# Rescheduling the attention and expert phases of the metaformer kernel: expert-bias matmuls given a new PSUM home, filler matmuls added, several TensorE and VectorE steps reordered

A Trainium2 kernel in raw Bass, reviewed for correctness before it was run.

## The reference

~~~python
import numpy as np
import jax
import jax.numpy as jnp
def _softmax(x, axis=-1):
    return jax.nn.softmax(x, axis=axis)
def _gelu(x):
    return jax.nn.gelu(x, approximate=True)
def _silu(x):
    return jax.nn.silu(x)
def _sigmoid(x):
    return jax.nn.sigmoid(x)
def _layernorm(x, axis=-1, eps=1e-05):
    m = jnp.mean(x, axis=axis, keepdims=True)
    v = jnp.var(x, axis=axis, keepdims=True)
    return (x - m) / jnp.sqrt(v + eps)
def _scatter_add(tgt, idx, src, axis=0):
    return tgt.at[idx].add(src)
def _segment_sum(src, seg, n):
    return jax.ops.segment_sum(src, seg, n)
kernel_name = 'mk_metaformer_d1_conv_nchw256_r4_eb007f'
def setup_inputs(seed: int=0):
    np.random.seed(seed)
    _w = jnp.asarray
    def _rec_inputs():
        import jax
        import jax.numpy as jnp
        _gk = jax.random.key(seed)
        x = -0.0005207 + 1.001 * jax.random.normal(jax.random.fold_in(_gk, 1), (2, 64, 16, 16), jnp.float32)
        return x
    x = _rec_inputs()
    def _L0_conv_setup():
        import jax, jax.numpy as jnp
        import numpy as np
        NUM_HEADS = 8
        AREA = 4
        EPS = 1e-05
        def _conv1x1(x, w):
            return jnp.einsum('bchw,oc->bohw', x, w)
        def _bn(y, g, b, m, v):
            s = g / jnp.sqrt(v + EPS)
            return y * s[None, :, None, None] + (b - m * s)[None, :, None, None]
        key = jax.random.key(seed)
        ks = jax.random.split(key, 16)
        B, C, H, W = (2, 64, 16, 16)
        d = {}
        d['x'] = jax.random.normal(ks[0], (B, C, H, W), jnp.float32)
        d['w_qk'] = jax.random.normal(ks[1], (2 * C, C), jnp.float32) * 0.06
        d['g_qk'] = jax.random.uniform(ks[2], (2 * C,), jnp.float32, 0.5, 1.5)
        d['b_qk'] = jax.random.normal(ks[3], (2 * C,), jnp.float32) * 0.1
        d['m_qk'] = jax.random.normal(ks[4], (2 * C,), jnp.float32) * 0.1
        d['v_qk'] = jax.random.uniform(ks[5], (2 * C,), jnp.float32, 0.5, 1.5)
        d['w_v'] = jax.random.normal(ks[6], (C, C), jnp.float32) * 0.06
        d['g_v'] = jax.random.uniform(ks[7], (C,), jnp.float32, 0.5, 1.5)
        d['b_v'] = jax.random.normal(ks[8], (C,), jnp.float32) * 0.1
        d['m_v'] = jax.random.normal(ks[9], (C,), jnp.float32) * 0.1
        d['v_v'] = jax.random.uniform(ks[10], (C,), jnp.float32, 0.5, 1.5)
        d['w_p'] = jax.random.normal(ks[11], (C, C), jnp.float32) * 0.06
        d['g_p'] = jax.random.uniform(ks[12], (C,), jnp.float32, 0.5, 1.5)
        d['b_p'] = jax.random.normal(ks[13], (C,), jnp.float32) * 0.1
        d['m_p'] = jax.random.normal(ks[14], (C,), jnp.float32) * 0.1
        d['v_p'] = jax.random.uniform(ks[15], (C,), jnp.float32, 0.5, 1.5)
        return d
    _L0_conv_all = _L0_conv_setup()
    _L0_conv_in = {k: v for k, v in _L0_conv_all.items() if k in ('w_qk', 'g_qk', 'b_qk', 'm_qk', 'v_qk', 'w_v', 'g_v', 'b_v', 'm_v', 'v_v', 'w_p', 'g_p', 'b_p', 'm_p', 'v_p')}
    del _L0_conv_all
    def _L0_ffn_setup():
        import jax, jax.numpy as jnp
        import numpy as np
        TOP_K = 2
        LN_EPS = 1e-05
        key = jax.random.key(seed)
        ks = jax.random.split(key, 8)
        B, S, D, E, H = (16, 256, 64, 8, 256)
        x = jax.random.normal(ks[0], (B, S, D), dtype=jnp.float32)
        Wr = jax.random.normal(ks[1], (D, E), dtype=jnp.float32) * 0.1
        br = jnp.zeros((E,), dtype=jnp.float32)
        ln_g = jnp.ones((E, D), dtype=jnp.float32)
        ln_b = jnp.zeros((E, D), dtype=jnp.float32)
        W1 = jax.random.normal(ks[2], (E, D, H), dtype=jnp.float32) * (1.0 / np.sqrt(D))
        b1 = jnp.zeros((E, H), dtype=jnp.float32)
        W2 = jax.random.normal(ks[3], (E, H, D), dtype=jnp.float32) * (1.0 / np.sqrt(H))
        b2 = jnp.zeros((E, D), dtype=jnp.float32)
        return {'x': x, 'Wr': Wr, 'br': br, 'ln_g': ln_g, 'ln_b': ln_b, 'W1': W1, 'b1': b1, 'W2': W2, 'b2': b2}
    _L0_ffn_all = _L0_ffn_setup()
    _L0_ffn_in = {k: v for k, v in _L0_ffn_all.items() if k in ('Wr', 'br', 'ln_g', 'ln_b', 'W1', 'b1', 'W2', 'b2')}
    del _L0_ffn_all
    return {'x': x, 'L0_conv_w_qk': _L0_conv_in['w_qk'], 'L0_conv_g_qk': _L0_conv_in['g_qk'], 'L0_conv_b_qk': _L0_conv_in['b_qk'], 'L0_conv_m_qk': _L0_conv_in['m_qk'], 'L0_conv_v_qk': _L0_conv_in['v_qk'], 'L0_conv_w_v': _L0_conv_in['w_v'], 'L0_conv_g_v': _L0_conv_in['g_v'], 'L0_conv_b_v': _L0_conv_in['b_v'], 'L0_conv_m_v': _L0_conv_in['m_v'], 'L0_conv_v_v': _L0_conv_in['v_v'], 'L0_conv_w_p': _L0_conv_in['w_p'], 'L0_conv_g_p': _L0_conv_in['g_p'], 'L0_conv_b_p': _L0_conv_in['b_p'], 'L0_conv_m_p': _L0_conv_in['m_p'], 'L0_conv_v_p': _L0_conv_in['v_p'], 'L0_ffn_Wr': _L0_ffn_in['Wr'], 'L0_ffn_br': _L0_ffn_in['br'], 'L0_ffn_ln_g': _L0_ffn_in['ln_g'], 'L0_ffn_ln_b': _L0_ffn_in['ln_b'], 'L0_ffn_W1': _L0_ffn_in['W1'], 'L0_ffn_b1': _L0_ffn_in['b1'], 'L0_ffn_W2': _L0_ffn_in['W2'], 'L0_ffn_b2': _L0_ffn_in['b2']}
def reference(x, L0_conv_w_qk, L0_conv_g_qk, L0_conv_b_qk, L0_conv_m_qk, L0_conv_v_qk, L0_conv_w_v, L0_conv_g_v, L0_conv_b_v, L0_conv_m_v, L0_conv_v_v, L0_conv_w_p, L0_conv_g_p, L0_conv_b_p, L0_conv_m_p, L0_conv_v_p, L0_ffn_Wr, L0_ffn_br, L0_ffn_ln_g, L0_ffn_ln_b, L0_ffn_W1, L0_ffn_b1, L0_ffn_W2, L0_ffn_b2):
    import jax
    import jax.numpy as jnp
    def _L0_conv_ref(x, w_qk, g_qk, b_qk, m_qk, v_qk, w_v, g_v, b_v, m_v, v_v, w_p, g_p, b_p, m_p, v_p):
        import jax, jax.numpy as jnp
        import numpy as np
        NUM_HEADS = 8
        AREA = 4
        EPS = 1e-05
        def _conv1x1(x, w):
            return jnp.einsum('bchw,oc->bohw', x, w)
        def _bn(y, g, b, m, v):
            s = g / jnp.sqrt(v + EPS)
            return y * s[None, :, None, None] + (b - m * s)[None, :, None, None]
        B, C, H, W = x.shape
        N = H * W
        hd = C // NUM_HEADS
        qk = _bn(_conv1x1(x, w_qk), g_qk, b_qk, m_qk, v_qk)
        qk = qk.reshape(B, 2 * C, N).transpose(0, 2, 1)
        vv = _bn(_conv1x1(x, w_v), g_v, b_v, m_v, v_v)
        vv = vv.reshape(B, C, N).transpose(0, 2, 1)
        Ba, Na = (B * AREA, N // AREA)
        qk = qk.reshape(Ba, Na, 2 * C)
        vv = vv.reshape(Ba, Na, C)
        q, k = (qk[..., :C], qk[..., C:])
        q = q.reshape(Ba, Na, NUM_HEADS, hd).transpose(0, 2, 3, 1)
        k = k.reshape(Ba, Na, NUM_HEADS, hd).transpose(0, 2, 3, 1)
        v = vv.reshape(Ba, Na, NUM_HEADS, hd).transpose(0, 2, 3, 1)
        scale = hd ** (-0.5)
        attn = jnp.einsum('bhdi,bhdj->bhij', q, k) * scale
        attn = jax.nn.softmax(attn, axis=-1)
        out = jnp.einsum('bhdj,bhij->bihd', v, attn)
        out = out.reshape(B, N, C).reshape(B, H, W, C).transpose(0, 3, 1, 2)
        return _bn(_conv1x1(out, w_p), g_p, b_p, m_p, v_p)
    def _L0_ffn_ref(x, Wr, br, ln_g, ln_b, W1, b1, W2, b2):
        import jax, jax.numpy as jnp
        import numpy as np
        TOP_K = 2
        LN_EPS = 1e-05
        B, S, D = x.shape
        N = B * S
        xt = x.reshape(N, D)
        logits = xt @ Wr + br
        probs = jax.nn.softmax(logits, axis=-1)
        top_p, top_idx = jax.lax.top_k(probs, TOP_K)
        weights = top_p / top_p.sum(axis=-1, keepdims=True)
        mu = xt.mean(axis=-1, keepdims=True)
        var = ((xt - mu) ** 2).mean(axis=-1, keepdims=True)
        xn = (xt - mu) * jax.lax.rsqrt(var + LN_EPS)
        xe = xn[None, :, :] * ln_g[:, None, :] + ln_b[:, None, :]
        h = jax.nn.gelu(jnp.einsum('end,edh->enh', xe, W1) + b1[:, None, :], approximate=False)
        y = jnp.einsum('enh,ehd->end', h, W2) + b2[:, None, :]
        y_tok = jnp.transpose(y, (1, 0, 2))
        sel = jnp.take_along_axis(y_tok, top_idx[:, :, None], axis=1)
        out = (weights[:, :, None] * sel).sum(axis=1)
        return out.reshape(B, S, D)
    def _gn(v, G=32, eps=1e-05):
        B_, C_, H_, W_ = v.shape
        g = v.reshape(B_, G, C_ // G, H_, W_)
        m = jnp.mean(g, axis=(2, 3, 4), keepdims=True)
        s = jnp.var(g, axis=(2, 3, 4), keepdims=True)
        return ((g - m) / jnp.sqrt(s + eps)).reshape(v.shape)
    def _ln_c(v, eps=1e-06):
        m = jnp.mean(v, axis=1, keepdims=True)
        s = jnp.var(v, axis=1, keepdims=True)
        return (v - m) / jnp.sqrt(s + eps)
    def _ln_t(v, eps=1e-05):
        m = jnp.mean(v, axis=-1, keepdims=True)
        s = jnp.var(v, axis=-1, keepdims=True)
        return (v - m) / jnp.sqrt(s + eps)
    def _to_tokens(v):
        B_, C_, H_, W_ = v.shape
        return v.reshape(B_, C_, H_ * W_).transpose(0, 2, 1)
    def _from_tokens(t, like):
        B_, C_, H_, W_ = like.shape
        return t.transpose(0, 2, 1).reshape(B_, C_, H_, W_)
    x = x + _L0_conv_ref(_ln_c(x), L0_conv_w_qk, L0_conv_g_qk, L0_conv_b_qk, L0_conv_m_qk, L0_conv_v_qk, L0_conv_w_v, L0_conv_g_v, L0_conv_b_v, L0_conv_m_v, L0_conv_v_v, L0_conv_w_p, L0_conv_g_p, L0_conv_b_p, L0_conv_m_p, L0_conv_v_p)
    t = _to_tokens(x)
    t = t + _L0_ffn_ref(_ln_t(t), L0_ffn_Wr, L0_ffn_br, L0_ffn_ln_g, L0_ffn_ln_b, L0_ffn_W1, L0_ffn_b1, L0_ffn_W2, L0_ffn_b2)
    x = _from_tokens(t, x)
    return x
_drawn_inputs = setup_inputs
def setup_inputs(seed=0):
    import zlib
    import numpy as np
    out = dict(_drawn_inputs(seed))
    spreads = {'L0_ffn_br': (0.0, 0.1),
     'L0_ffn_ln_g': (1.0, 0.2),
     'L0_ffn_ln_b': (0.0, 0.1),
     'L0_ffn_b1': (0.0, 0.1),
     'L0_ffn_b2': (0.0, 0.1)}
    factors = {'L0_conv_b_qk': 7.008,
     'L0_conv_m_qk': 15.698,
     'L0_conv_v_qk': 18.074,
     'L0_conv_g_qk': 6.104}
    for name, (base, spread) in spreads.items():
        noise = np.random.default_rng([zlib.crc32(name.encode()), seed]).standard_normal(out[name].shape)
        drawn = base * np.exp(spread * noise) if base else spread * noise
        out[name] = jnp.asarray(drawn.astype(out[name].dtype))
    for name, factor in factors.items():
        out[name] = (out[name] * factor).astype(out[name].dtype)
    return out
~~~

## The kernel before

This version passed the check below.

~~~python
from contextlib import ExitStack
import numpy as np
import concourse.bass as bass
from concourse import mybir
F32 = mybir.dt.float32
F32R = mybir.dt.float32r
BF16 = mybir.dt.bfloat16
U32 = mybir.dt.uint32
ALU = mybir.AluOpType
ACT = mybir.ActivationFunctionType
AX = mybir.AxisListType
P = 128
B, C, N = 2, 64, 256
HEADS, HD = 8, 8
AREAS = 4
T = N // AREAS
HALVES = 2
NH = N // HALVES
AH = AREAS // HALVES
HP = HEADS // 2
E, HID = 8, 256
CH = E * HID // P
CE = HID // P
EP = E // 2
EPS_BN, EPS_C, EPS_T = 1e-5, 1e-6, 1e-5
CENTER = N
MEAN_B = CENTER + P
IDENT = 0
MEAN_D = IDENT + P
HMASK = MEAN_D + 1
IOTA = HMASK + HEADS
NEGHALF = IOTA + E
QSCALE = NEGHALF + 4
FOLD = QSCALE + 8
NCONST = FOLD + C
GAMMA, BETA, MEAN, VAR = 0, 4, 8, 12
LNG = 16
LNB = LNG + E
B2 = LNB + E
B1 = B2 + EP
BR = B1 + CH
WR = BR + E
NPAR = WR + E
H_RING, G_RING = 3, 6
LAG = 2
NORM2_AT = 5
WARM = 6
def metaformer(nc, x_split, x_double, consts, params, wqkv, wproj, w1, w2, out):
    ctx = ExitStack()
    with ctx:
        def sb(name, shape, dt=F32):
            return ctx.enter_context(nc.sbuf_tensor(name, shape, dt))
        def sem(name):
            return ctx.enter_context(nc.semaphore(name))
        xs = sb("xs", [P, N + P + B])
        xd = sb("xd", [P, B, N])
        cst = sb("cst", [P, NCONST])
        par = sb("par", [P, NPAR])
        wq = sb("wq", [P, 3, P])
        wp = sb("wp", [P, B, P])
        w1s = sb("w1s", [P, E * HID])
        w2s = sb("w2s", [P, CH, C])
        warm = sb("warm", [P, 512], BF16)
        xc = sb("xc", [P, N])
        sq = sb("sq", [P, N])
        vare = sb("vare", [P, HALVES, B])
        rstd = sb("rstd", [P, HALVES, B])
        rstdw = sb("rstdw", [P, HALVES, B, C])
        xn = sb("xn", [P, N])
        kaff = sb("kaff", [P, N])
        kmask = sb("kmask", [P, AREAS, HEADS, T])
        qblk = sb("qblk", [P, AREAS, B, T])
        vblk = sb("vblk", [P, AREAS * HP, 32])
        bnv = sb("bnv", [P, 4])
        bnr = sb("bnr", [P, 4])
        bnst0 = sb("bnst0", [P, 8])
        bnms = sb("bnms", [P, 4])
        bnst = sb("bnst", [P, 8])
        ptot = sb("ptot", [P, 1])
        xt = sb("xt", [P, B, N])
        rowmax = sb("rowmax", [P, 2, HEADS])
        sdif = sb("sdif", [P, 2, HEADS, T])
        prob = sb("prob", [P, 2, HEADS * T])
        rsum = sb("rsum", [P, AREAS, HEADS])
        rz = sb("rz", [P, AREAS, HEADS])
        rzw = sb("rzw", [P, AREAS, HEADS, P // HEADS])
        probT = sb("probT", [P, 2, HP, P])
        rzs = sb("rzs", [P, HALVES, AH * P])
        on = sb("on", [P, HALVES, AH, B, T])
        x1 = sb("x1", [P, HALVES, B, NH])
        xc2 = sb("xc2", [P, HALVES, B, NH])
        sq2 = sb("sq2", [P, HALVES, B, NH])
        var2 = sb("var2", [P, HALVES, 2, B])
        rstd2 = sb("rstd2", [P, HALVES, 2, B])
        rstdw2 = sb("rstdw2", [P, HALVES, B, P])
        xn2 = sb("xn2", [P, HALVES, B * NH])
        xr = sb("xr", [P, HALVES, B * NH], F32R)
        lgs = sb("lgs", [P, HALVES, B, E])
        lg = sb("lg", [P, HALVES, B, E])
        top = sb("top", [P, HALVES, B, 8])
        topi = sb("topi", [P, HALVES, B, 8], U32)
        dif = sb("dif", [P, HALVES, B])
        th = sb("th", [P, HALVES, B])
        g12 = sb("g12", [P, HALVES, 2, B])
        eq = sb("eq", [P, HALVES, 2, B, E])
        gate = sb("gate", [P, B, E, C])
        gateT = sb("gateT", [P, HALVES, EP, B * NH])
        w1hi = sb("w1hi", [P, E * HID], F32R)
        w1lo = sb("w1lo", [P, E * HID], F32R)
        w1g = sb("w1g", [P, 2, HID])
        cb = sb("cb", [P, CH])
        hg = sb("hg", [P, G_RING, B * NH])
        yg = sb("yg", [P, 2, B * NH])
        acc = sb("acc", [P, HALVES, B * NH])
        res = sb("res", [C, HALVES, B, NH])
        tiny = sb("tiny", [P, 1])
        bank = [ctx.enter_context(nc.psum_tensor(f"bank{i}", [P, 512], F32)) for i in range(8)]
        XC = [bank[7], bank[6]]
        VARB = [bank[5], bank[4]]
        RB = [bank[3], bank[2]]
        QP = [bank[0], bank[4]]
        KP = [bank[1], bank[5]]
        VP = [bank[7], bank[6]]
        S = [bank[0], bank[1]]
        PT = [bank[2], bank[3]]
        OT = [bank[4], bank[5]]
        RZ = bank[6]
        MISC = bank[7]
        ROUT = [bank[4], bank[5]]
        GATE = [bank[4], bank[5]]
        H = [bank[0], bank[1], bank[2]]
        Y = [bank[3], bank[6]]
        FIN = [bank[4], bank[5]]
        ident = cst[:, IDENT:IDENT + P]
        (l_xs, l_cst, l_par, l_wq, l_wp, l_xd, l_w1a, l_w1b, l_w2) = (
            sem("l_" + n) for n in ("xs", "cst", "par", "wq", "wp", "xd", "w1a", "w1b", "w2"))
        stored = sem("stored")
        (p_xc, p_var, p_rb, p_q, p_k, p_v, p_pt, p_s, p_t, p_o, p_rz, p_cb, p_proj, p_xc2, p_var2,
         p_rb2, p_lg, p_gate, p_h, p_y, p_fin) = (sem("p_" + n) for n in (
            "xc", "var", "rb", "q", "k", "v", "ptot", "s", "t", "o", "rz", "cb", "proj", "xc2",
            "var2", "rb2", "lg", "gate", "h", "y", "fin"))
        (a_sq, a_q, a_v, a_p, a_pt, a_rzs, a_sq2, a_th, a_g) = (sem("a_" + n) for n in (
            "sq", "q", "v", "prob", "probT", "rzs", "sq2", "tanh", "gelu"))
        (v_xc, v_vare, v_xn, v_bn, v_kaff, v_kmask, v_ptot, v_xt, v_max, v_sub, v_sum, v_rz, v_on,
         v_x1, v_xc2, v_var2, v_xn2, v_hi, v_lo, v_lg, v_top, v_g12, v_eq, v_gate, v_gateT,
         v_cb, v_yg, v_acc, v_res, v_rstdw, v_rzw, v_rstdw2) = (sem("v_" + n) for n in (
            "xc", "vare", "xn", "bn", "kaff", "kmask", "ptot", "xt", "max", "sub", "sum", "rz",
            "on", "x1", "xc2", "var2", "xn2", "hi", "lo", "lg", "top", "g12", "eq", "gate",
            "gateT", "cb", "yg", "acc", "res", "rstdw", "rzw", "rstdw2"))
        (g_warm, g_zero, g_rstd, g_bnr, g_kmask, g_w1hi, g_w1g, g_w1lo, g_rstd2) = (
            sem("g_" + n) for n in (
                "warm", "zero", "rstd", "bnr", "kmask", "w1hi", "w1g", "w1lo", "rstd2"))
        block = ctx.enter_context(nc.Block())
        @block.sync
        def _(sp):
            sp.dma_start(xs[:, :], x_split).then_inc(l_xs, 16)
            sp.dma_start(par[:, :], params).then_inc(l_par, 16)
            sp.dma_start(cst[:, :], consts).then_inc(l_cst, 16)
            sp.dma_start(wq[:, :, :], wqkv).then_inc(l_wq, 16)
            sp.dma_start(w1s[0:C, :], w1).then_inc(l_w1a, 16)
            sp.dma_start(w1s[C:P, :], w1).then_inc(l_w1b, 16)
            sp.dma_start(wp[:, :, :], wproj).then_inc(l_wp, 16)
            sp.dma_start(xd[:, :, :], x_double).then_inc(l_xd, 16)
            sp.dma_start(w2s[:, :, :], w2).then_inc(l_w2, 16)
            for f in range(HALVES):
                sp.wait_ge(v_res, f + 1)
                sp.dma_start(out[f], res[:, f]).then_inc(stored, 16)
            sp.wait_ge(stored, 16 * HALVES)
        @block.gpsimd
        def _(pool):
            pool.memset(warm[:, :], 0.0).then_inc(g_warm, 1)
            pool.memset(qblk[:, :, :, :], 0.0).then_inc(g_zero, 1)
            pool.memset(vblk[:, :, :], 0.0).then_inc(g_zero, 1)
            pool.wait_ge(l_cst, 16)
            pool.wait_ge(v_bn, 1)
            pool.tensor_tensor(bnr[:, :], bnv[:, :], cst[:, NEGHALF:NEGHALF + 4], ALU.pow)\
                .then_inc(g_bnr, 1)
            for f in range(HALVES):
                pool.wait_ge(v_vare, f + 1)
                pool.tensor_tensor(rstd[:, f], vare[:, f], cst[:, NEGHALF:NEGHALF + B], ALU.pow)\
                    .then_inc(g_rstd, 1)
            pool.wait_ge(l_par, 16)
            pool.wait_ge(l_w1a, 16)
            pool.wait_ge(l_w1b, 16)
            def w1_hi(e):
                cols = slice(e * HID, (e + 1) * HID)
                pool.tensor_scalar(w1hi[:, cols], w1s[:, cols], par[:, LNG + e:LNG + e + 1], 1.0,
                                   ALU.mult, ALU.mult).then_inc(g_w1hi, 1)
            def w1_g(e):
                if e >= 2:
                    pool.wait_ge(g_w1lo, e - 1)
                cols = slice(e * HID, (e + 1) * HID)
                pool.tensor_scalar(w1g[:, e % 2], w1s[:, cols], par[:, LNG + e:LNG + e + 1], 1.0,
                                   ALU.mult, ALU.mult).then_inc(g_w1g, 1)
            def w1_lo(e):
                cols = slice(e * HID, (e + 1) * HID)
                pool.wait_ge(g_w1g, e + 1)
                pool.wait_ge(g_w1hi, e + 1)
                pool.tensor_tensor(w1lo[:, cols], w1g[:, e % 2], w1hi[:, cols].bitcast(F32),
                                   ALU.subtract).then_inc(g_w1lo, 1)
            def norm2(f):
                for i in range(2):
                    pool.wait_ge(v_var2, 2 * f + i + 1)
                    pool.tensor_tensor(rstd2[:, f, i], var2[:, f, i],
                                       cst[:, NEGHALF:NEGHALF + B], ALU.pow).then_inc(g_rstd2, 1)
            for a in range(1, AREAS, 2):
                pool.wait_ge(v_kaff, a // AH + 1)
                pool.tensor_tensor(
                    kmask[:, a], kaff[:, None, a * T:(a + 1) * T].broadcast_to((P, HEADS, T)),
                    cst[:, HMASK:HMASK + HEADS, None].broadcast_to((P, HEADS, T)), ALU.mult)\
                    .then_inc(g_kmask, 1)
            for e in range(E):
                w1_hi(e)
                w1_g(e)
                w1_lo(e)
                if e == NORM2_AT:
                    norm2(0)
            norm2(1)
        @block.scalar
        def _(act):
            act.wait_ge(g_warm, 1)
            act.activation(tiny[:, :], warm[:, 0:1], ACT.Exp)
            act.wait_ge(p_xc, 1)
            act.activation(sq[:, 0:NH], XC[0][:, 0:NH], ACT.Square).then_inc(a_sq, 1)
            act.wait_ge(v_xc, 1)
            act.activation(sq[:, NH:N], XC[1][:, 0:NH], ACT.Square).then_inc(a_sq, 1)
            act.wait_ge(v_bn, 5)
            act.wait_ge(g_zero, 2)
            for f in range(HALVES):
                act.wait_ge(p_q, f + 1)
                for b in range(B):
                    rows = slice(b * C, (b + 1) * C)
                    act.activation(qblk[rows, AH * f:AH * (f + 1), b, :],
                                   QP[f][rows, 0:NH].rearrange("p (a i) -> p a i", a=AH),
                                   ACT.Identity, bias=bnst[rows, 4:5], scale=bnst[rows, 0:1])\
                        .then_inc(a_q, 1)
                act.wait_ge(p_v, f + 1)
                for i in range(AH):
                    for h in range(2):
                        rows, cols = slice(h * T, (h + 1) * T), slice(16 * h, 16 * h + 16)
                        a = AH * f + i
                        act.activation(vblk[rows, HP * a:HP * (a + 1), cols],
                                       VP[f][i * T:(i + 1) * T, 0:P].rearrange("p (a c) -> p a c", c=32)[:, :, cols],
                                       ACT.Copy).then_inc(a_v, 1)
            def exp(a):
                act.wait_ge(v_sub, a + 1)
                if a >= 2:
                    act.wait_ge(p_t, a - 1)
                    act.wait_ge(v_sum, a - 1)
                act.activation(prob[:, a % 2, :], sdif[:, a % 2].rearrange("p h j -> p (h j)"),
                               ACT.Exp).then_inc(a_p, 1)
            def turned(a):
                act.wait_ge(p_t, a + 1)
                if a >= 2:
                    act.wait_ge(p_o, a - 1)
                act.activation(probT[:, a % 2].rearrange("p h i -> p (h i)"), PT[a % 2][:, :],
                               ACT.Copy).then_inc(a_pt, 1)
            def inverse_sums(f):
                act.wait_ge(p_rz, f + 1)
                act.activation(rzs[:, f, :], RZ[:, f * AH * P:(f + 1) * AH * P], ACT.Copy,
                               scale=bnst[:, 2:3]).then_inc(a_rzs, 1)
            def squares2(f):
                act.wait_ge(p_xc2, f + 1)
                act.activation(sq2[:, f].rearrange("p b n -> p (b n)"), MISC[:, 0:B * NH],
                               ACT.Square).then_inc(a_sq2, 1)
            def tanh(f):
                act.wait_ge(v_top, 5 * f + 5)
                act.activation(th[:, f, :], dif[:, f, :], ACT.Tanh, scale=0.5).then_inc(a_th, 1)
            def gelu(f, c):
                n = f * CH + c
                if n == 0:
                    act.wait_ge(v_cb, 1)
                act.wait_ge(p_h, n + 1)
                if n >= G_RING:
                    act.wait_ge(p_y, n - G_RING + 1)
                act.activation(hg[:, n % G_RING, :], H[n % H_RING][:, 0:B * NH], ACT.Gelu,
                               bias=cb[:, c:c + 1]).then_inc(a_g, 1)
            exp(0)
            exp(1)
            turned(0)
            turned(1)
            exp(2)
            inverse_sums(0)
            exp(3)
            turned(2)
            squares2(0)
            turned(3)
            inverse_sums(1)
            act.activation(tiny[:, :], warm[:, 0:1], ACT.Gelu)
            pieces = {(0, 4): lambda: tanh(0), (0, 5): lambda: squares2(1), (0, 13): lambda: tanh(1)}
            for f in range(HALVES):
                for c in range(CH):
                    if (f, c) in pieces:
                        pieces[f, c]()
                    gelu(f, c)
        @block.vector
        def _(dve):
            dve.wait_ge(l_par, 16)
            dve.tensor_scalar(bnv[:, :], par[:, VAR:VAR + 4], EPS_BN, None, ALU.add).then_inc(v_bn, 1)
            dve.wait_ge(p_xc, 2)
            dve.tensor_copy(xc[:, NH:N], XC[1][:, 0:NH]).then_inc(v_xc, 1)
            dve.wait_ge(a_sq, 1)
            dve.tensor_copy(xc[:, 0:NH], XC[0][:, 0:NH]).then_inc(v_xc, 1)
            dve.wait_ge(g_bnr, 1)
            dve.tensor_tensor(bnst0[:, 0:4], par[:, GAMMA:GAMMA + 4], bnr[:, :], ALU.mult)\
                .then_inc(v_bn, 1)
            for f in range(HALVES):
                dve.wait_ge(p_var, f + 1)
                dve.tensor_scalar(vare[:, f, :], VARB[f][:, 0:B], EPS_C, None, ALU.add)\
                    .then_inc(v_vare, 1)
            dve.wait_ge(v_bn, 2)
            dve.tensor_tensor(bnms[:, :], par[:, MEAN:MEAN + 4], bnst0[:, 0:4], ALU.mult)\
                .then_inc(v_bn, 1)
            dve.wait_ge(v_bn, 3)
            dve.tensor_tensor(bnst0[:, 4:8], par[:, BETA:BETA + 4], bnms[:, :], ALU.subtract)\
                .then_inc(v_bn, 1)
            dve.wait_ge(v_bn, 4)
            dve.wait_ge(l_cst, 16)
            dve.tensor_tensor(bnst[:, :], bnst0[:, :], cst[:, QSCALE:QSCALE + 8], ALU.mult)\
                .then_inc(v_bn, 1)
            dve.wait_ge(v_xc, 2)
            for f in range(HALVES):
                dve.wait_ge(g_rstd, f + 1)
                dve.tensor_copy(rstdw[:, f], rstd[:, f, :, None].broadcast_to((P, B, C))).then_inc(v_rstdw, 1)
            for f in range(HALVES):
                dve.wait_ge(p_rb, f + 1)
                dve.tensor_tensor(xn[:, f * NH:(f + 1) * NH], xc[:, f * NH:(f + 1) * NH],
                                  RB[f][:, 0:NH], ALU.mult).then_inc(v_xn, 1)
            dve.wait_ge(v_bn, 5)
            def k_affine(f):
                dve.wait_ge(p_k, f + 1)
                dve.tensor_scalar(kaff[:, f * NH:(f + 1) * NH], KP[f][:, 0:NH], bnst[:, 1:2],
                                  bnst[:, 5:6], ALU.mult, ALU.add).then_inc(v_kaff, 1)
            def k_masked(a):
                dve.wait_ge(v_kaff, a // AH + 1)
                dve.tensor_tensor(
                    kmask[:, a], kaff[:, None, a * T:(a + 1) * T].broadcast_to((P, HEADS, T)),
                    cst[:, HMASK:HMASK + HEADS, None].broadcast_to((P, HEADS, T)), ALU.mult)\
                    .then_inc(v_kmask, 1)
            def score_max(a):
                dve.wait_ge(p_s, a + 1)
                dve.tensor_reduce(rowmax[:, a % 2, :], S[a % 2][:, :].rearrange("p (h j) -> p h j", h=HEADS),
                                  AX.X, ALU.max).then_inc(v_max, 1)
            def score_sub(a):
                dve.wait_ge(v_max, a + 1)
                if a >= 2:
                    dve.wait_ge(a_p, a - 1)
                dve.tensor_tensor(sdif[:, a % 2], S[a % 2][:, :].rearrange("p (h j) -> p h j", h=HEADS),
                                  rowmax[:, a % 2, :, None].broadcast_to((P, HEADS, T)),
                                  ALU.subtract).then_inc(v_sub, 1)
            def prob_sum(a):
                dve.wait_ge(a_p, a + 1)
                dve.tensor_reduce(rsum[:, a, :], prob[:, a % 2, :].rearrange("p (h j) -> p h j", h=HEADS),
                                  AX.X, ALU.add).then_inc(v_sum, 1)
            def prob_inverse(f):
                areas = slice(AH * f, AH * (f + 1))
                dve.wait_ge(v_sum, AH * (f + 1))
                dve.reciprocal(rz[:, areas, :], rsum[:, areas, :]).then_inc(v_rz, 1)
                dve.wait_ge(v_rz, f + 1)
                dve.tensor_copy(rzw[:, areas].rearrange("p a h r -> p (a h) r"),
                                rz[:, areas, :].rearrange("p a h -> p (a h)")[:, :, None]
                                .broadcast_to((P, AH * HEADS, P // HEADS))).then_inc(v_rzw, 1)
            def normalise(f):
                dve.wait_ge(p_o, AH * (f + 1))
                dve.wait_ge(a_rzs, f + 1)
                dve.tensor_tensor(on[:, f].rearrange("p a b i -> p (a b i)"), OT[f][:, 0:AH * P],
                                  rzs[:, f, :], ALU.mult).then_inc(v_on, 1)
            def residual(f):
                dve.wait_ge(p_proj, f + 1)
                dve.wait_ge(v_xt, 1)
                dve.scalar_tensor_tensor(out=x1[:, f], in0=MISC[:, 0:B * NH].rearrange("p (b n) -> p b n", b=B),
                                         scalar=bnst[:, 3:4], in1=xt[:, :, f * NH:(f + 1) * NH],
                                         op0=ALU.mult, op1=ALU.add).then_inc(v_x1, 1)
            def centred2(f):
                dve.wait_ge(a_sq2, f + 1)
                dve.tensor_copy(xc2[:, f].rearrange("p b n -> p (b n)"), MISC[:, 0:B * NH])\
                    .then_inc(v_xc2, 1)
            def variance2(f):
                dve.wait_ge(p_var2, f + 1)
                dve.tensor_scalar(var2[:, f, 0, :], ROUT[f][:, 0:B], 1.0 + EPS_T, EPS_T * EPS_T,
                                  ALU.mult, ALU.add).then_inc(v_var2, 1)
                dve.tensor_scalar(var2[:, f, 1, :], ROUT[f][:, 0:B], EPS_T, None, ALU.add)\
                    .then_inc(v_var2, 1)
            def spread2(f):
                dve.wait_ge(g_rstd2, 2 * f + 1)
                dve.tensor_copy(rstdw2[:, f], rstd2[:, f, 0, :, None].broadcast_to((P, B, P)))\
                    .then_inc(v_rstdw2, 1)
            def normed2(f):
                dve.wait_ge(p_rb2, f + 1)
                dve.wait_ge(v_xc2, f + 1)
                dve.tensor_tensor(xn2[:, f, :], xc2[:, f].rearrange("p b n -> p (b n)"),
                                  MISC[:, 0:B * NH], ALU.mult).then_inc(v_xn2, 1)
                dve.wait_ge(v_xn2, f + 1)
                dve.tensor_copy(xr[:, f, :], xn2[:, f, :]).then_inc(v_hi, 1)
                dve.wait_ge(v_hi, f + 1)
                dve.tensor_tensor(xr[C:P, f, :], xn2[C:P, f, :], xr[C:P, f, :].bitcast(F32),
                                  ALU.subtract).then_inc(v_lo, 1)
            def router(f):
                dve.wait_ge(p_lg, f + 1)
                dve.wait_ge(g_rstd2, 2 * f + 2)
                dve.tensor_tensor(lgs[:, f], ROUT[f][:, 64:64 + B * E].rearrange("p (b e) -> p b e", b=B),
                                  rstd2[:, f, 1, :, None].broadcast_to((P, B, E)), ALU.mult)\
                    .then_inc(v_lg, 1)
                dve.wait_ge(v_lg, 2 * f + 1)
                dve.tensor_tensor(lg[:, f], lgs[:, f], par[:, None, BR:BR + E].broadcast_to((P, B, E)),
                                  ALU.add).then_inc(v_lg, 1)
                dve.wait_ge(v_lg, 2 * f + 2)
                for b in range(B):
                    dve.max(top[:, f, b, :], lg[:, f, b, :]).then_inc(v_top, 1)
                dve.wait_ge(v_top, 5 * f + 2)
                for b in range(B):
                    dve.max_index(topi[:, f, b, :], top[:, f, b, :], lg[:, f, b, :]).then_inc(v_top, 1)
                dve.tensor_tensor(dif[:, f, :], top[:, f, :, 0], top[:, f, :, 1], ALU.subtract)\
                    .then_inc(v_top, 1)
                dve.wait_ge(v_top, 5 * f + 5)
                for i in range(2):
                    dve.tensor_tensor(eq[:, f, i], cst[:, None, IOTA:IOTA + E].broadcast_to((P, B, E)),
                                      topi[:, f, :, i:i + 1].broadcast_to((P, B, E)), ALU.is_equal)\
                        .then_inc(v_eq, 1)
            def gates(f):
                dve.wait_ge(a_th, f + 1)
                dve.tensor_scalar(g12[:, f, 0, :], th[:, f, :], 0.5, 0.5, ALU.mult, ALU.add)\
                    .then_inc(v_g12, 1)
                dve.tensor_scalar(g12[:, f, 1, :], th[:, f, :], -0.5, 0.5, ALU.mult, ALU.add)\
                    .then_inc(v_g12, 1)
                dve.wait_ge(v_g12, 2 * f + 2)
                for i in range(2):
                    dve.wait_ge(v_eq, 4 * f + 2)
                    dve.tensor_tensor(eq[:, f, i], eq[:, f, i],
                                      g12[:, f, i, :, None].broadcast_to((P, B, E)), ALU.mult)\
                        .then_inc(v_eq, 1)
                dve.wait_ge(v_eq, 4 * f + 4)
                if f == 1:
                    dve.wait_ge(p_gate, 2)
                dve.tensor_tensor(gate[:, :, :, :], eq[:, f, 0, :, :, None].broadcast_to((P, B, E, C)),
                                  eq[:, f, 1, :, :, None].broadcast_to((P, B, E, C)), ALU.add)\
                    .then_inc(v_gate, 1)
            def gates_turned(f, i):
                dve.wait_ge(p_gate, 2 * f + i + 1)
                dve.tensor_copy(gateT[:, f, 2 * i:2 * i + 2, :].rearrange("p e n -> p (e n)"),
                                GATE[f][:, :]).then_inc(v_gateT, 1)
            def mix(f, p):
                n = f * EP + p
                dve.wait_ge(p_y, f * CH + 2 * CE * (p + 1))
                dve.wait_ge(v_gateT, 2 * f + p // 2 + 1)
                dst = acc[:, f, :] if p == 0 else yg[:, p % 2, :]
                dve.scalar_tensor_tensor(out=dst, in0=Y[n % 2][:, 0:B * NH], scalar=par[:, B2 + p:B2 + p + 1],
                                         in1=gateT[:, f, p, :], op0=ALU.add, op1=ALU.mult)\
                    .then_inc(v_yg, 1)
                dve.wait_ge(v_yg, n + 1)
                if p > 0:
                    if p > 1:
                        dve.wait_ge(v_acc, f * (EP - 1) + p - 1)
                    dve.tensor_tensor(acc[:, f, :], acc[:, f, :], yg[:, p % 2, :], ALU.add)\
                        .then_inc(v_acc, 1)
            def result(f):
                dve.wait_ge(p_fin, f + 1)
                dve.tensor_tensor(res[:, f].rearrange("p b n -> p (b n)"), FIN[f][0:C, 0:B * NH],
                                  x1[0:C, f].rearrange("p b n -> p (b n)"), ALU.add).then_inc(v_res, 1)
            k_affine(0)
            k_masked(0)
            k_affine(1)
            k_masked(2)
            score_max(0)
            score_max(1)
            score_sub(0)
            score_sub(1)
            dve.wait_ge(p_pt, 1)
            dve.tensor_scalar(ptot[:, :], MISC[:, 384:385], bnst[:, 3:4], bnst[:, 7:8], ALU.mult, ALU.add)\
                .then_inc(v_ptot, 1)
            prob_sum(0)
            dve.wait_ge(l_xd, 16)
            dve.wait_ge(v_ptot, 1)
            dve.tensor_scalar(xt[:, :, :].rearrange("p b n -> p (b n)"), xd[:, :, :].rearrange("p b n -> p (b n)"),
                              ptot[:, 0:1], None, ALU.add).then_inc(v_xt, 1)
            prob_sum(1)
            prob_inverse(0)
            score_max(2)
            dve.wait_ge(p_cb, 1)
            dve.tensor_tensor(cb[:, :], MISC[:, 400:400 + CH], par[:, B1:B1 + CH], ALU.add)\
                .then_inc(v_cb, 1)
            score_sub(2)
            normalise(0)
            score_max(3)
            residual(0)
            score_sub(3)
            prob_sum(2)
            centred2(0)
            variance2(0)
            prob_sum(3)
            prob_inverse(1)
            spread2(0)
            normed2(0)
            normalise(1)
            router(0)
            residual(1)
            gates(0)
            gates_turned(0, 0)
            centred2(1)
            variance2(1)
            gates_turned(0, 1)
            mix(0, 0)
            spread2(1)
            normed2(1)
            mix(0, 1)
            router(1)
            mix(0, 2)
            gates(1)
            gates_turned(1, 0)
            gates_turned(1, 1)
            mix(0, 3)
            result(0)
            for p in range(EP):
                mix(1, p)
            result(1)
        @block.tensor
        def _(pe):
            pe.wait_ge(g_warm, 1)
            for _ in range(WARM):
                pe.matmul(bank[0][:, :], warm[:, 0:P], warm[:, :], start=True, stop=True)
            pe.wait_ge(l_xs, 16)
            for f in range(HALVES):
                pe.matmul(XC[f][:, 0:NH], xs[:, CENTER:CENTER + P], xs[:, f * NH:(f + 1) * NH],
                          start=True, stop=True).then_inc(p_xc, 1)
            for f in range(HALVES):
                pe.wait_ge(a_sq, f + 1)
                pe.matmul(VARB[f][:, 0:B], sq[:, f * NH:(f + 1) * NH], xs[:, MEAN_B:MEAN_B + B],
                          start=True, stop=True).then_inc(p_var, 1)
            pe.wait_ge(l_cst, 16)
            for f in range(HALVES):
                pe.wait_ge(v_rstdw, f + 1)
                pe.transpose(RB[f][:, 0:NH], rstdw[:, f].rearrange("p b c -> p (b c)"), ident)\
                    .then_inc(p_rb, 1)
            pe.wait_ge(l_wq, 16)
            for f in range(HALVES):
                pe.wait_ge(v_xn, f + 1)
                x_f = xn[:, f * NH:(f + 1) * NH]
                if f == 1:
                    pe.wait_ge(v_vare, 2)
                pe.matmul(KP[f][:, 0:NH], wq[:, 1, :], x_f, start=True, stop=True).then_inc(p_k, 1)
                pe.matmul(QP[f][:, 0:NH], wq[:, 0, :], x_f, start=True, stop=True).then_inc(p_q, 1)
                if f == 0:
                    pe.wait_ge(v_xc, 2)
                    pe.wait_ge(a_sq, 2)
                mm = pe.matmul(VP[f][:, 0:P], x_f, wq[:, 2, :], start=True, stop=True)
                mm.then_inc(p_v, 1)
            def scores(a):
                if a < 2:
                    pe.wait_ge(a_q, 2 * B if a == 1 and AH == 1 else B)
                    pe.wait_ge(v_kaff, 1)
                if a >= 2:
                    pe.wait_ge(a_q, 2 * B)
                    pe.wait_ge(v_sub, a - 1)
                pe.wait_ge(g_kmask if a % 2 else v_kmask, a // 2 + 1)
                pe.matmul(S[a % 2][:, :], qblk[:, a].rearrange("p b i -> p (b i)"),
                          kmask[:, a].rearrange("p h j -> p (h j)"), start=True, stop=True)\
                    .then_inc(p_s, 1)
            def turn(a):
                pe.wait_ge(a_p, a + 1)
                if a < 2:
                    pe.wait_ge(v_xn, 2)
                else:
                    pe.wait_ge(a_pt, a - 1)
                for h in range(HP):
                    mm = pe.transpose(PT[a % 2][:, h * P:(h + 1) * P], prob[:, a % 2, h * P:(h + 1) * P], ident)
                mm.then_inc(p_t, 1)
            def attend(a):
                f, i = a // AH, a % AH
                pe.wait_ge(a_pt, a + 1)
                pe.wait_ge(a_v, 2 * AH * (f + 1))
                if a == 0:
                    pe.wait_ge(a_q, 2 * B)
                    pe.wait_ge(v_kaff, 2)
                for h in range(HP):
                    mm = pe.matmul(OT[f][32 * h:32 * h + 32, i * P:(i + 1) * P], vblk[:, a * HP + h, :],
                                   probT[:, a % 2, h, :], start=True, stop=True)
                mm.then_inc(p_o, 1)
            def inverse_rows(f):
                pe.wait_ge(v_rzw, f + 1)
                if f == 0:
                    pe.wait_ge(a_v, 2 * AH * HALVES)
                else:
                    pe.wait_ge(a_rzs, 1)
                for a in range(AH * f, AH * (f + 1)):
                    mm = pe.transpose(RZ[:, a * P:(a + 1) * P], rzw[:, a].rearrange("p h r -> p (h r)"), ident)
                mm.then_inc(p_rz, 1)
            def shift_of_v():
                pe.wait_ge(l_wp, 16)
                pe.wait_ge(v_bn, 5)
                pe.wait_ge(a_v, 2 * AH)
                pe.matmul(MISC[:, 384:385], wp[:, 0, :], bnst[:, 6:7], start=True, stop=True)\
                    .then_inc(p_pt, 1)
            def expert_bias(c0, c1):
                if c0 == 0:
                    pe.wait_ge(l_w1a, 16)
                    pe.wait_ge(l_w1b, 16)
                    pe.wait_ge(v_ptot, 1)
                for c in range(c0, c1):
                    e = c // CE
                    mm = pe.matmul(MISC[:, 400 + c:401 + c], w1s[:, c * P:(c + 1) * P],
                                   par[:, LNB + e:LNB + e + 1], start=True, stop=True)
                if c1 == CH:
                    mm.then_inc(p_cb, 1)
            def project(f):
                pe.wait_ge(v_on, f + 1)
                if f == 0:
                    pe.wait_ge(v_cb, 1)
                else:
                    pe.wait_ge(v_xn2, 1)
                for b in range(B):
                    mm = pe.matmul(MISC[:, b * NH:(b + 1) * NH], wp[:, b, :], on[:, f, :, b, :],
                                   start=True, stop=True)
                mm.then_inc(p_proj, 1)
            def centre2(f):
                pe.wait_ge(v_x1, f + 1)
                pe.matmul(MISC[:, 0:B * NH], xs[:, CENTER:CENTER + P],
                          x1[:, f].rearrange("p b n -> p (b n)"), start=True, stop=True).then_inc(p_xc2, 1)
            def var2_rows(f):
                pe.wait_ge(a_sq2, f + 1)
                for b in range(B):
                    mm = pe.matmul(ROUT[f][:, b:b + 1], sq2[:, f, b, :], cst[:, MEAN_D:MEAN_D + 1],
                                   start=True, stop=True)
                mm.then_inc(p_var2, 1)
            def spread2(f):
                pe.wait_ge(v_rstdw2, f + 1)
                pe.wait_ge(v_xc2, f + 1)
                for b in range(B):
                    mm = pe.transpose(MISC[:, b * NH:(b + 1) * NH], rstdw2[:, f, b, :], ident)
                mm.then_inc(p_rb2, 1)
            def logits(f):
                pe.wait_ge(v_xc2, f + 1)
                pe.wait_ge(v_var2, 2 * f + 2)
                for b in range(B):
                    mm = pe.matmul(ROUT[f][:, 64 + b * E:64 + (b + 1) * E], xc2[:, f, b, :],
                                   par[:, WR:WR + E], start=True, stop=True)
                mm.then_inc(p_lg, 1)
            def gate_rows(f, i):
                if i == 0:
                    pe.wait_ge(v_gate, f + 1)
                else:
                    pe.wait_ge(v_gateT, 2 * f + 1)
                for p in range(2 * i, 2 * i + 2):
                    for b in range(B):
                        mm = pe.transpose(GATE[f][:, ((p % 2) * B + b) * NH:((p % 2) * B + b + 1) * NH],
                                          gate[:, b, 2 * p:2 * p + 2, :].rearrange("p e c -> p (e c)"), ident)
                mm.then_inc(p_gate, 1)
            def hidden(f, c):
                n = f * CH + c
                e = c // CE
                if f == 0 and c % CE == 0:
                    pe.wait_ge(g_w1hi, e + 1)
                    pe.wait_ge(g_w1lo, e + 1)
                if c == 0:
                    pe.wait_ge(v_lo, f + 1)
                if n >= H_RING:
                    pe.wait_ge(a_g, n - H_RING + 1)
                pe.matmul(H[n % H_RING][:, 0:B * NH], w1hi[:, c * P:(c + 1) * P], xr[:, f, :],
                          start=True, stop=False)
                pe.matmul(H[n % H_RING][:, 0:B * NH], w1lo[:, c * P:(c + 1) * P], xr[:, f, :],
                          start=False, stop=True).then_inc(p_h, 1)
            def expert_out(f, c):
                n = f * CH + c
                e, half = c // CE, c % CE
                pair = f * EP + e // 2
                if n == 0:
                    pe.wait_ge(l_w2, 16)
                if c % (2 * CE) == 0 and pair >= 2:
                    pe.wait_ge(v_yg, pair - 1)
                if n == 2 * CE:
                    pe.wait_ge(a_rzs, 2)
                pe.wait_ge(a_g, n + 1)
                rows = slice(C * (e % 2), C * (e % 2) + C)
                pe.matmul(Y[pair % 2][rows, 0:B * NH], w2s[:, c, :], hg[:, n % G_RING, :],
                          start=(half == 0), stop=(half == CE - 1)).then_inc(p_y, 1)
            def sum_rows(f):
                pe.wait_ge(v_acc, (EP - 1) * (f + 1))
                pe.wait_ge(v_gateT, 2 * f + 2)
                pe.matmul(FIN[f][0:C, 0:B * NH], cst[:, FOLD:FOLD + C], acc[:, f, :], start=True, stop=True)\
                    .then_inc(p_fin, 1)
            scores(0)
            scores(1)
            shift_of_v()
            expert_bias(0, 8)
            turn(0)
            scores(2)
            turn(1)
            expert_bias(8, CH)
            attend(0)
            scores(3)
            attend(1)
            inverse_rows(0)
            turn(2)
            project(0)
            turn(3)
            centre2(0)
            attend(2)
            var2_rows(0)
            attend(3)
            inverse_rows(1)
            logits(0)
            spread2(0)
            between = {
                (0, 2): [lambda: project(1)],
                (0, 4): [lambda: centre2(1)],
                (0, 6): [lambda: var2_rows(1), lambda: gate_rows(0, 0)],
                (0, 7): [lambda: logits(1), lambda: gate_rows(0, 1)],
                (0, 9): [lambda: spread2(1)],
                (0, 14): [lambda: gate_rows(1, 0)],
                (0, 15): [lambda: gate_rows(1, 1)],
                (1, 4): [lambda: sum_rows(0)],
            }
            steps = [(f, c) for f in range(HALVES) for c in range(CH)]
            for n, (f, c) in enumerate(steps):
                hidden(f, c)
                if n >= LAG:
                    expert_out(*steps[n - LAG])
                for piece in between.get((f, c), []):
                    piece()
            for step in steps[-LAG:]:
                expert_out(*step)
            sum_rows(1)
def shape_constants():
    row = np.arange(P)
    same = row[:, None] // C == row[None, :] // C
    first = np.zeros((P, P + B), np.float32)
    first[:, 0:P] = np.eye(P) - same / C
    first[:, P:P + B] = (row[:, None] // C == np.arange(B)) / C
    c = np.zeros((P, NCONST), np.float32)
    c[:, IDENT:IDENT + P] = np.eye(P)
    c[:, MEAN_D] = 1.0 / P
    c[:, HMASK:HMASK + HEADS] = (row[:, None] % C) // HD == np.arange(HEADS)
    c[:, IOTA:IOTA + E] = np.arange(E)
    c[:, NEGHALF:NEGHALF + 4] = -0.5
    c[:, QSCALE:QSCALE + 8] = 1.0
    c[:, [QSCALE, QSCALE + 4]] = HD ** -0.5
    c[:, FOLD:FOLD + C] = row[:, None] % C == np.arange(C)
    return first, c
def kernel(**inputs):
    import concourse.bacc as bacc
    from concourse.bass_utils import run_bass_kernel_spmd
    a = {k.replace("L0_", ""): np.asarray(v) for k, v in inputs.items()}
    x = a["x"].reshape(B, C, N)
    split = lambda v: np.tile(v, 2)
    head = lambda v: np.repeat(v.reshape(HEADS, 1, HD), B, 1).reshape(P)
    par = np.zeros((P, NPAR), np.float32)
    for col, kind in ((GAMMA, "g"), (BETA, "b"), (MEAN, "m"), (VAR, "v")):
        qk = a[f"conv_{kind}_qk"]
        par[:, col] = split(qk[:C])
        par[:, col + 1] = split(qk[C:])
        par[:, col + 2] = head(a[f"conv_{kind}_v"])
        par[:, col + 3] = split(a[f"conv_{kind}_p"])
    par[:, LNG:LNG + E] = np.tile(a["ffn_ln_g"].T, (2, 1))
    par[:C, LNB:LNB + E] = a["ffn_ln_b"].T
    par[:, B2:B2 + EP] = a["ffn_b2"].reshape(EP, P).T
    par[:, B1:B1 + CH] = a["ffn_b1"].reshape(CH, P).T
    par[:, BR:BR + E] = a["ffn_br"]
    par[:C, WR:WR + E] = a["ffn_Wr"]
    wqkv = np.zeros((B, C, 3, P), np.float32)
    wproj = np.zeros((HEADS, B, HD, B, 2, C), np.float32)
    wv = np.zeros((B, C, HEADS, B, HD), np.float32)
    for b in range(B):
        wqkv[b, :, 0, b * C:(b + 1) * C] = a["conv_w_qk"][:C].T
        wqkv[b, :, 1, b * C:(b + 1) * C] = a["conv_w_qk"][C:].T
        wv[b, :, :, b, :] = a["conv_w_v"].T.reshape(C, HEADS, HD)
        for copy in range(2):
            wproj[:, b, :, b, copy, :] = a["conv_w_p"].T.reshape(HEADS, HD, C)
    wqkv[:, :, 2, :] = wv.reshape(B, C, P)
    first, rest = shape_constants()
    arrays = {
        "x_split": np.concatenate([x.reshape(P, N), first], 1),
        "x_double": np.tile(x.transpose(1, 0, 2), (2, 1, 1)),
        "consts": rest,
        "params": par,
        "wqkv": wqkv.reshape(P, 3, P),
        "wproj": wproj.reshape(P, B, P),
        "w1": a["ffn_W1"].transpose(1, 0, 2).reshape(C, E * HID),
        "w2": a["ffn_W2"].reshape(CH, P, C).transpose(1, 0, 2),
    }
    arrays = {k: np.ascontiguousarray(v) for k, v in arrays.items()}
    nc = bacc.Bacc("TRN2", target_bir_lowering=False, num_devices=1)
    aps = [nc.dram_tensor(k, v.shape, F32, kind="ExternalInput").ap() for k, v in arrays.items()]
    out = nc.dram_tensor("out", (HALVES, C, B, NH), F32, kind="ExternalOutput").ap()
    metaformer(nc, *aps, out)
    r = run_bass_kernel_spmd(nc, [arrays], core_ids=[0])
    got = np.asarray(r.results[0]["out"])
    return np.ascontiguousarray(got.transpose(2, 1, 0, 3)).reshape(a["x"].shape)
~~~

## The change

The change aims to shorten TensorE idle gaps and keep its clock warm. Filler matmuls on the zeroed `warm` tile go where the engine would wait. The expert-bias products use only the 64 meaningful rows of `w1s`, and they move out of the shared `MISC` bank into a slice of bank 2 so they run in one go. Score, projection, centring and gate-transpose steps are reordered so that work which is ready is issued earlier and the second half's gate rows no longer hold up the last mix of the first half.

~~~diff
--- before.py
+++ after.py
@@ -43,8 +43,9 @@
 NPAR = WR + E
 H_RING, G_RING = 3, 6
 LAG = 2
 NORM2_AT = 5
+FILL = [8, 2, 8, 0, 0, 0]
 WARM = 6
 def metaformer(nc, x_split, x_double, consts, params, wqkv, wproj, w1, w2, out):
     ctx = ExitStack()
     with ctx:
@@ -121,8 +122,9 @@
         QP = [bank[0], bank[4]]
         KP = [bank[1], bank[5]]
         VP = [bank[7], bank[6]]
         S = [bank[0], bank[1]]
+        BIAS = bank[2][:, 256:256 + CH]
         PT = [bank[2], bank[3]]
         OT = [bank[4], bank[5]]
         RZ = bank[6]
         MISC = bank[7]
@@ -155,10 +157,10 @@
         def _(sp):
             sp.dma_start(xs[:, :], x_split).then_inc(l_xs, 16)
             sp.dma_start(par[:, :], params).then_inc(l_par, 16)
             sp.dma_start(cst[:, :], consts).then_inc(l_cst, 16)
+            sp.dma_start(w1s[0:C, :], w1).then_inc(l_w1a, 16)
             sp.dma_start(wq[:, :, :], wqkv).then_inc(l_wq, 16)
-            sp.dma_start(w1s[0:C, :], w1).then_inc(l_w1a, 16)
             sp.dma_start(w1s[C:P, :], w1).then_inc(l_w1b, 16)
             sp.dma_start(wp[:, :, :], wproj).then_inc(l_wp, 16)
             sp.dma_start(xd[:, :, :], x_double).then_inc(l_xd, 16)
             sp.dma_start(w2s[:, :, :], w2).then_inc(l_w2, 16)
@@ -464,8 +466,10 @@
             score_max(0)
             score_max(1)
             score_sub(0)
             score_sub(1)
+            dve.wait_ge(p_cb, 1)
+            dve.tensor_tensor(cb[:, :], BIAS, par[:, B1:B1 + CH], ALU.add).then_inc(v_cb, 1)
             dve.wait_ge(p_pt, 1)
             dve.tensor_scalar(ptot[:, :], MISC[:, 384:385], bnst[:, 3:4], bnst[:, 7:8], ALU.mult, ALU.add)\
                 .then_inc(v_ptot, 1)
             prob_sum(0)
@@ -475,11 +479,8 @@
                               ptot[:, 0:1], None, ALU.add).then_inc(v_xt, 1)
             prob_sum(1)
             prob_inverse(0)
             score_max(2)
-            dve.wait_ge(p_cb, 1)
-            dve.tensor_tensor(cb[:, :], MISC[:, 400:400 + CH], par[:, B1:B1 + CH], ALU.add)\
-                .then_inc(v_cb, 1)
             score_sub(2)
             normalise(0)
             score_max(3)
             residual(0)
@@ -505,33 +506,47 @@
             mix(0, 1)
             router(1)
             mix(0, 2)
             gates(1)
+            mix(0, 3)
             gates_turned(1, 0)
             gates_turned(1, 1)
-            mix(0, 3)
             result(0)
             for p in range(EP):
                 mix(1, p)
             result(1)
         @block.tensor
         def _(pe):
+            def keep_warm(n, scratch):
+                for _ in range(n):
+                    pe.matmul(scratch[:, :], warm[:, 0:P], warm[:, :], start=True, stop=True)
+            def expert_bias(c0, c1):
+                if c0 == 0:
+                    pe.wait_ge(l_w1a, 16)
+                    pe.wait_ge(l_par, 16)
+                for c in range(c0, c1):
+                    e = c // CE
+                    mm = pe.matmul(BIAS[:, c:c + 1], w1s[0:C, c * P:(c + 1) * P],
+                                   par[0:C, LNB + e:LNB + e + 1], start=True, stop=True)
+                if c1 == CH:
+                    mm.then_inc(p_cb, 1)
             pe.wait_ge(g_warm, 1)
-            for _ in range(WARM):
-                pe.matmul(bank[0][:, :], warm[:, 0:P], warm[:, :], start=True, stop=True)
+            keep_warm(WARM, bank[0])
             pe.wait_ge(l_xs, 16)
             for f in range(HALVES):
                 pe.matmul(XC[f][:, 0:NH], xs[:, CENTER:CENTER + P], xs[:, f * NH:(f + 1) * NH],
                           start=True, stop=True).then_inc(p_xc, 1)
             for f in range(HALVES):
                 pe.wait_ge(a_sq, f + 1)
                 pe.matmul(VARB[f][:, 0:B], sq[:, f * NH:(f + 1) * NH], xs[:, MEAN_B:MEAN_B + B],
                           start=True, stop=True).then_inc(p_var, 1)
+            keep_warm(FILL[0], bank[0])
             pe.wait_ge(l_cst, 16)
             for f in range(HALVES):
                 pe.wait_ge(v_rstdw, f + 1)
                 pe.transpose(RB[f][:, 0:NH], rstdw[:, f].rearrange("p b c -> p (b c)"), ident)\
                     .then_inc(p_rb, 1)
+            keep_warm(FILL[1], bank[0])
             pe.wait_ge(l_wq, 16)
             for f in range(HALVES):
                 pe.wait_ge(v_xn, f + 1)
                 x_f = xn[:, f * NH:(f + 1) * NH]
@@ -558,8 +573,9 @@
             def turn(a):
                 pe.wait_ge(a_p, a + 1)
                 if a < 2:
                     pe.wait_ge(v_xn, 2)
+                    pe.wait_ge(v_cb, 1)
                 else:
                     pe.wait_ge(a_pt, a - 1)
                 for h in range(HP):
                     mm = pe.transpose(PT[a % 2][:, h * P:(h + 1) * P], prob[:, a % 2, h * P:(h + 1) * P], ident)
@@ -589,23 +605,12 @@
                 pe.wait_ge(v_bn, 5)
                 pe.wait_ge(a_v, 2 * AH)
                 pe.matmul(MISC[:, 384:385], wp[:, 0, :], bnst[:, 6:7], start=True, stop=True)\
                     .then_inc(p_pt, 1)
-            def expert_bias(c0, c1):
-                if c0 == 0:
-                    pe.wait_ge(l_w1a, 16)
-                    pe.wait_ge(l_w1b, 16)
-                    pe.wait_ge(v_ptot, 1)
-                for c in range(c0, c1):
-                    e = c // CE
-                    mm = pe.matmul(MISC[:, 400 + c:401 + c], w1s[:, c * P:(c + 1) * P],
-                                   par[:, LNB + e:LNB + e + 1], start=True, stop=True)
-                if c1 == CH:
-                    mm.then_inc(p_cb, 1)
             def project(f):
                 pe.wait_ge(v_on, f + 1)
                 if f == 0:
-                    pe.wait_ge(v_cb, 1)
+                    pe.wait_ge(v_ptot, 1)
                 else:
                     pe.wait_ge(v_xn2, 1)
                 for b in range(B):
                     mm = pe.matmul(MISC[:, b * NH:(b + 1) * NH], wp[:, b, :], on[:, f, :, b, :],
@@ -679,35 +684,38 @@
                     .then_inc(p_fin, 1)
             scores(0)
             scores(1)
             shift_of_v()
-            expert_bias(0, 8)
+            expert_bias(0, CH)
+            keep_warm(FILL[2], bank[3])
             turn(0)
             scores(2)
             turn(1)
-            expert_bias(8, CH)
+            scores(3)
+            keep_warm(FILL[3], bank[5])
             attend(0)
-            scores(3)
             attend(1)
             inverse_rows(0)
+            keep_warm(FILL[4], bank[5])
+            project(0)
             turn(2)
-            project(0)
+            centre2(0)
             turn(3)
-            centre2(0)
+            var2_rows(0)
             attend(2)
-            var2_rows(0)
             attend(3)
             inverse_rows(1)
             logits(0)
+            keep_warm(FILL[5], bank[0])
             spread2(0)
             between = {
                 (0, 2): [lambda: project(1)],
                 (0, 4): [lambda: centre2(1)],
                 (0, 6): [lambda: var2_rows(1), lambda: gate_rows(0, 0)],
                 (0, 7): [lambda: logits(1), lambda: gate_rows(0, 1)],
                 (0, 9): [lambda: spread2(1)],
-                (0, 14): [lambda: gate_rows(1, 0)],
-                (0, 15): [lambda: gate_rows(1, 1)],
+                (1, 1): [lambda: gate_rows(1, 0)],
+                (1, 3): [lambda: gate_rows(1, 1)],
                 (1, 4): [lambda: sum_rows(0)],
             }
             steps = [(f, c) for f in range(HALVES) for c in range(CH)]
             for n, (f, c) in enumerate(steps):
~~~

## The check

The check is the build for the chip, then a run in the instruction-level simulator with its race detector on. The run must end, and the outputs must be finite and agree with the reference within bounds. The ways it can end:

A. it passes
B. a data race: two accesses to the same memory (SBUF, PSUM or DRAM) that nothing orders, a PSUM bank conflict among them
C. a semaphore race: a wait that different increments can meet, or an increment or clear that is not ordered with a wait and can change what the wait sees
D. deadlock or hang: instructions wait on each other for ever, whether the build finds the cycle, the simulator stops, or the run times out
E. NaN or inf turns up in an output or on the way
F. wrong values: finite, but they differ from the reference by more than the check allows
G. a read of memory that was never written or still holds another tile's data, or an access out of bounds
H. the build refuses the kernel: no space, an operand or instruction that the hardware rules do not allow, or a check of the builder such as low-precision accumulation
I. the chip stops the program with an error

## The review, before the run

**Bank 2 (`BIAS`, `RB[1]`, `PT[0]`, later `H[2]`)** deserves the least trust, because it has a new tenant.
- `expert_bias` writes columns 256–271. The earlier reader of the bank is VectorE's second `xn` multiply. TensorE has already passed `pe.wait_ge(v_xn, f + 1)` with f=1, so that read is over.
- VectorE reads `BIAS` after `p_cb`, which sits on the last of the 16 matmuls.
- The next writer is `turn(0)`, which now carries `pe.wait_ge(v_cb, 1)`. ScalarE touches the bank only after `p_t`.
- Each bias matmul is a complete `start=True` group on its own column, so cleared written-bits cost nothing.

**Bias operands.** `w1s[0:C, ...]` and `par[0:C, ...]` both have 64 rows, and the dropped rows of `LNB` were zero on the host, so the sums are unchanged. `l_w1a` covers the rows read. The DMA behind `l_w1b` writes other partitions. `l_par` is now awaited directly.

**Bank 7 (`MISC`).** Only column 384 is live before `project(0)`, and VectorE reads it for `ptot`. `project(0)` now waits `v_ptot` instead of `v_cb`, which covers that read. `shift_of_v` had already waited for `a_v` ≥ 4, the `VP[0]` reads.

**Filler matmuls.** `FILL` is [8, 2, 8, 0, 0, 0].
- The first two runs write bank 0, which no other engine reads before `QP[0]`.
- The third writes bank 3. Its reader of `RB[0]` finished under `v_xn` ≥ 2, and `PT[1]` is written later by the same engine.
- The other three runs issue nothing.

**Early deadlock trace.**
- VectorE blocks on `p_cb` after `score_sub(1)`. TensorE reaches it after `scores(1)` and `shift_of_v`, neither of which needs anything later from VectorE.
- `scores(3)` needs `v_sub` ≥ 2 and `g_kmask` ≥ 2, both available.
- `project(0)` now stands before `turn(2)` and needs `v_on` = 1. That needs `p_o` = 2 and `a_rzs` = 1. ScalarE reaches `inverse_sums(0)` after `exp(2)`, which needs `v_sub` = 3 from the already issued `scores(2)`. No cycle.
- `residual(0)` follows `score_max(3)`, which needs `p_s` = 4, already issued.
- `centre2(0)` needs `v_x1` = 1. `turn(3)` needs `a_p` = 4, so `v_sub` = 4, which VectorE reaches after `residual(0)`.
- `var2_rows(0)` needs `squares2(0)`, behind `turned(2)`, whose `p_t` = 3 is met.

**Reuse in that stretch.** `var2_rows(0)` writes bank 4 (`OT[0]`). `normalise(0)` has read it, because `project(0)` waited `v_on`. `attend(2)` and `attend(3)` use bank 5. `H[0]` and `H[1]` reuse the score banks after `a_p` ≥ 4, which follows `score_sub(3)`. `H[2]` and `Y[0]` follow `a_pt` 3 and 4.

**Gate move.**
- `mix(0, 3)` needs `p_y` ≥ 16, which `expert_out` of step 15 supplies at step 17 (1,1), before `gate_rows(1, 0)` in that step.
- `gate_rows(1, 0)` waits `v_gate` ≥ 2. `gates(1)` precedes `mix(0, 3)` on VectorE and needs `mix(0, 2)`, with `p_y` 12 at step 13, and `tanh(1)`, which `router(1)` releases once TensorE has passed step 9.
- `p_gate` then goes 3 and 4. `gate_rows(1, 1)` at step 19 waits `v_gateT` ≥ 3, supplied by `gates_turned(1, 0)` after `mix(0, 3)`.
- At step 18, `expert_out` for pair 4 wants `v_yg` ≥ 3, already met.
- `sum_rows(0)` at step 20 wants `v_acc` ≥ 3 and `v_gateT` ≥ 2. `result(0)` follows, and `mix(1, 0)` gets `p_y` = 20 at step 21. Every count is reached in order.
- Bank 5 for `GATE[1]` is free because `router(1)` read `ROUT[1]` before `gates(1)`. `sum_rows(1)` waits `v_gateT` ≥ 4.
- `mix(1, 1)` rewrites `yg[:, 1]` after `result(0)`, which transitively follows `v_acc` = 3.

**Semaphores.** Each moved wait is on a counter raised by a single engine in program order or by a single DMA. `cb` is ready long before `gelu` waits on `v_cb`.

**Numerics and build.** No arithmetic changes. Slicing `BIAS` again is ordinary access-pattern indexing, already done elsewhere. The 64-row contraction starts at partition 0.

Chances: A 0.92, B 0.03, C 0.01, D 0.02, E 0.003, F 0.007, G 0.005, H 0.004, I 0.001.

Forecast: A.

## The result

The version passed the check.

## Which parts matter

Each of these was run through the same check:

- the change without its part at lines 159 to 481 (from `sp.dma_start(wq[:, :, :], wqkv).then_inc(l_wq, 16)`) of the kernel before: deadlocked ("DeadlockException: Deadlock detected! / simulate(): machine quiescent with 21 timeline(s) still parked — deadlock: /   core 0 I-120: parked on SemWait { wait: SyncWait { sync_type: semaphore, id: 155, ant_name: Some("v_var2"), wait_mode: sem_ge_imm, wait_value: Some(1), wait_reg: None }, receive_overhead_ns: 35 }")
- the change without its part at lines 593 to 683 (from `def expert_bias(c0, c1):`) of the kernel before: deadlocked ("DeadlockException: Deadlock detected! / simulate(): machine quiescent with 46 timeline(s) still parked — deadlock: /   core 0 I-120: parked on SemWait { wait: SyncWait { sync_type: semaphore, id: 155, ant_name: Some("v_var2"), wait_mode: sem_ge_imm, wait_value: Some(1), wait_reg: None }, receive_overhead_ns: 35 }")

## Why

The change holds because the bias step moved as a whole. Its products, their reader, the waits around them and the bank they use were all changed together. The two runs with a part left out show that half of the move deadlocks.

**VectorE side left old (first run, deadlocked).** TensorE still has the new `pe.wait_ge(v_cb, 1)` in `turn(0)`, and `turn(0)` stands before `scores(2)`. VectorE has the old order, where `score_max(2)` stands before the add that raises `v_cb`. `score_max(2)` waits for `p_s` ≥ 3, which only `scores(2)` supplies. So TensorE waits at `turn(0)` for VectorE, and VectorE waits at `score_max(2)` for TensorE. The passing version puts the add straight after `score_sub(1)`, ahead of `score_max(2)`.

**TensorE side left old (second run, deadlocked).** By the hunk's line numbers, the omitted range runs from the old `def expert_bias` to the call `expert_bias(0, 8)`. The old function therefore replaces the new one and contains `pe.wait_ge(v_ptot, 1)`. VectorE now has `dve.wait_ge(p_cb, 1)` before the instruction that raises `v_ptot`. TensorE waits for `v_ptot` before any bias product, while VectorE waits for `p_cb`, which comes after them. With `expert_bias(8, CH)` gone as well, nothing would raise `p_cb`. The passing version waits only for `l_w1a` and `l_par`, both raised by DMAs.

Both messages print a wait for `v_var2` ≥ 1. The only wait with that value is the first in GPSIMD's `norm2(0)`. It is a victim further down; the cycles above come from the code.

**Bank 2.** `BIAS = bank[2][:, 256:256 + CH]` shares its bank with `RB[1]` before it and `PT[0]` after it.
- TensorE has passed `pe.wait_ge(v_xn, f + 1)` with f=1 before the bias products, so the read of `RB[1]` is over.
- `turn(0)` rewrites all 512 columns. Its wait on `a_p` ≥ 1 needs nothing later on VectorE than `score_sub(0)`, which precedes the add there, so it would not cover the add's read. `pe.wait_ge(v_cb, 1)` does. A version without that line was not run.

**Bank 7.** `project(0)` now waits for `v_ptot`, the last read of column 384. `normalise(0)`, which raises `v_on`, comes after VectorE's own `dve.wait_ge(v_ptot, 1)`, so by the code `v_on` ≥ 1 already follows that read.

**Bias values.** The host fills `LNB` only in rows `:C`, so contracting over `w1s[0:C, ...]` drops products with zero. Waiting for `l_w1a` alone covers those rows.

**Early projection.** `project(0)` now precedes `turn(2)`. It needs `v_on` ≥ 1, which rests on `attend(0)`, `attend(1)`, `inverse_rows(0)` and `scores(2)`, all earlier on TensorE.

**Gate rows.** VectorE now runs `mix(0, 3)` before `gates_turned(1, 0)`. `mix(0, 3)` needs `p_y` ≥ 16, and the sixteenth product is issued at step 17, which is (1, 1), because `LAG` is 2. `gate_rows(1, 1)` waits for `v_gateT` ≥ 3 at (1, 3), after that product. Left at (0, 15), it would have stood before the product that releases `mix(0, 3)`, and the two engines would have waited for each other. This was not run.

**Fillers.** Only three of the six counts are non-zero. They write bank 0 before `QP[0]` and bank 3 between `RB[0]` and `PT[1]`, where no other engine holds live data. No run isolates the fillers.

## On a chip

The pass does not show that the filler matmuls keep TensorE's clock up or that the new order is faster. The Trainium skill's TensorE page says the clock gate follows a free-running activity window, and nothing shown here measures it.

## The review in hindsight

The forecast was right. The deciding step was the early trace: "VectorE blocks on `p_cb` after `score_sub(1)`. TensorE reaches it after `scores(1)` and `shift_of_v`, neither of which needs anything later from VectorE." Both runs with a part left out fail around this bias hand-over, so the review looked in the right place. Its gate trace also found that the sixteenth `p_y` comes at step 17, ahead of both moved gate steps.

There is one real gap. The review says "`l_par` is now awaited directly" but never mentions that `pe.wait_ge(v_ptot, 1)` left `expert_bias`. With VectorE now waiting for `p_cb` before it raises `v_ptot`, that removal is a condition for finishing. The review also does not say that the add must stand before `score_max(2)` once `turn(0)` waits for `v_cb`. The conclusion was sound, but the two facts the runs expose were left implicit.

## What to carry to other kernels

When a producer and its consumer move earlier on two in-order engines, go through every wait attached to them. Look for waits that existed only for the old buffer, and before deleting one check whether a later access still relied on it. For each wait added or kept, find the increment that meets it and check that nothing ahead of that increment on its engine waits for something behind the new wait. Both runs with half of such a move deadlocked, and the printed semaphore belonged to a victim further down. Derive the cycle from code order, not from the parked instruction that the tool names.
